# A change to a kernel

A Trainium2 kernel in raw Bass. Each change is traced through the code before it is run; then its result is given, and at the end why.

## The inputs

From the reference program:

~~~python
kernel_name = 'mk_vit_tower_d1_tok_img1024_r4_b8dba6'
~~~

The reference program's inputs, by name, type and shape:

~~~text
x: float32 [32, 3, 112, 112]
L0_tok_W: float32 [256, 768]
L0_tok_b: float32 [256]
L0_attn_WQ: float32 [1024, 256]
L0_attn_bQ: float32 [1024]
L0_attn_WK: float32 [1024, 256]
L0_attn_bK: float32 [1024]
L0_attn_WV: float32 [1024, 256]
L0_attn_bV: float32 [1024]
L0_attn_WO: float32 [256, 1024]
L0_attn_bO: float32 [256]
L0_attn_Wg: float32 [1024, 256]
L0_attn_bg: float32 [1024]
L0_attn_alpha_logit: float32 [16, 64]
L0_attn_ln_gamma: float32 [256]
L0_attn_ln_beta: float32 [256]
L0_ffn_gate_w: float32 [32, 256]
L0_ffn_gate_bias: float32 [32]
L0_ffn_w_gate: float32 [32, 128, 256]
L0_ffn_w_up: float32 [32, 128, 256]
L0_ffn_w_down: float32 [32, 256, 128]
L0_ffn_sh_gate: float32 [256, 256]
L0_ffn_sh_up: float32 [256, 256]
L0_ffn_sh_down: float32 [256, 256]
~~~

## The kernel

This version passes the check below. Parts that the changes do not touch are left out, as marked.

~~~python
from contextlib import ExitStack
import concourse.bass as bass
from concourse import mybir
ALU = mybir.AluOpType
ACT = mybir.ActivationFunctionType
AX = mybir.AxisListType
F32 = mybir.dt.float32
F32R = mybir.dt.float32r
P = 128
IMAGES, SEQ, D = 32, 49, 256
PATCH_D = 768
HEADS, D_HEAD = 16, 64
D_INNER = HEADS * D_HEAD
EXPERTS, SHARED, TOP_GROUPS, ROUTE_SCALE = 32, 2, 4, 2.5
ROUTE_GROUPS = 8
EPS = 1e-5
TOKENS = IMAGES * SEQ
GT = 2 * SEQ
GROUPS = 4
BT = GROUPS * GT
BLOCKS = TOKENS // BT
KD = D // P
KP = PATCH_D // P
CH = D_INNER // P
STARTS = (0, 9, 17, 25, 33, 41)
LENS = (9, 8, 8, 8, 8, 8)
HALF = 4
MIN_DECAY = 1e-8
QOFF = [2 * s for s in STARTS]
ENDS = [2 * (s + n) for s, n in zip(STARTS, LENS)]
KOFF = [sum(ENDS[:j]) for j in range(len(ENDS))]
KCOLS = sum(ENDS)
POWERS = SEQ + HALF
STEPS = 2 * BLOCKS
PAIRS = (EXPERTS + SHARED) // 2
# ... lines 36 to 44 stand in the diff
        def sem(name):
            return ctx.enter_context(nc.semaphore(name))
        bank = [ctx.enter_context(nc.psum_tensor(f"bank{i}", [P, 512], F32)) for i in range(8)]
        xn = [sb("xn_hi", KD * TOKENS, F32R), sb("xn_lo", KD * TOKENS, F32R)]
        mov = sb("moving_parts", 2 * CH * BT, F32R)
        wbuf = [sb("weights_even", 2 * PAIR_COLS, F32R), sb("weights_odd", 2 * PAIR_COLS, F32R)]
        w_edge = sb("weights_tok_out", 2 * CH * D, F32R)
        og = sb("gated_heads", CH * TOKENS)
        token_store = sb("token_store", BLOCKS * GROUPS * D)
        raw = sb("weights_raw", 2 * PAIR_COLS)
# ... lines 55 to 69 stand in the diff
        q_dec, at = cut(work, at, 2 * BT)
        k_dec, at = cut(work, at, GROUPS * KCOLS)
        probs, at = cut(work, at, 2 * BT)
        v_ch, at = cut(work, at, BT)
        v_tok, at = cut(work, at, GROUPS * P)
        gate, at = cut(work, at, BT)
# ... lines 76 to 78 left out
                 for j in range(len(ENDS))]
        at = 0
        y_ch, at = cut(work, at, KD * BT)
# ... lines 82 to 94 stand in the diff
        patch_raw[1] = og[:, 3584:3584 + KP * BT]
        h_ch, at = cut(og, at, KD * BT)
        x2_tok, at = cut(og, at, GROUPS * D)
        z_tok, at = cut(og, at, GROUPS * D)
        xn_ch, at = cut(og, at, KD * BT)
# ... lines 100 to 102 left out
        at = 0
        silu_g, weighted, hidden, comb = [], [], [], []
        for e in range(2):
            t, at = cut(og, at, BT)
            silu_g.append(t)
            t, at = cut(og, at, BT)
            weighted.append(t)
            t, at = cut(og, at, BT)
            hidden.append(t)
        for k in range(2):
            t, at = cut(og, at, 2 * BT)
            comb.append(t)
        def og_at(c, b):
            return og[:, bass.ds(c * TOKENS + b * BT, BT)]
        def xn_at(part, k, b):
            return xn[part][:, k * TOKENS + b * BT:k * TOKENS + (b + 1) * BT]
# ... lines 119 to 121 left out
            return token_store[:, b * GROUPS * D + m * BT:b * GROUPS * D + (m + 1) * BT]
        def mov_at(part, c):
# ... lines 124 to 139 stand in the diff
        sd = small[0:GT, 36:36 + GROUPS]
        rstd = small[0:GT, 40:40 + GROUPS]
# ... lines 142 to 150 left out
        s_consts_in = sem("consts_in")
# ... lines 152 to 155 left out
        s_patch_lo_odd = sem("patch_lo_odd")
        s_chunk_split = sem("chunk_split")
# ... lines 158 to 164 stand in the diff
        s_weighted_done = sem("weighted_done")
        s_added = sem("added")
# ... lines 167 to 187 left out
        s_masked = sem("masked")
# ... lines 189 to 202 left out
        s_exp_done = sem("exp_done")
        s_x3_turned = sem("x3_turned")
        s_x3_copied = sem("x3_copied")
        s_logits = sem("logits")
        s_comb_done = sem("comb_done")
        s_comb_turned = sem("comb_turned")
        s_pair0_split = sem("pair0_split")
        s_x3_hi = sem("x3_hi")
# ... lines 211 to 231 left out
        s_r_step = sem("r_step")
# ... lines 233 to 243 left out
        def _(sp):
            def load_patches(b):
                for i in range(KP // 2):
                    cols = slice(2 * i * BT, 2 * (i + 1) * BT)
                    sp.dma_start(patch_raw[b % 2][:, cols], patches[:, b, cols]).then_inc(s_patch_in[b % 2][i], 16)
            load_patches(0)
            sp.dma_start(par[:, :], params).then_inc(s_params_in, 16)
# ... lines 251 to 257 stand in the diff
                sp.dma_start(raw[:, c * CHUNK_COLS:(c + 1) * CHUNK_COLS], w_qkvg[c]).then_inc(s_chunk_in[c], 16)
            sp.dma_start(raw[:, 2 * CHUNK_COLS:3 * CHUNK_COLS], w_o[0]).then_inc(s_wo_in, 16)
            for b in range(2, BLOCKS):
                sp.wait_ge(s_patch_hi, KP * (b - 1))
                sp.wait_ge(s_patch_lo, KP + (b - 2) * KP // 2)
                if b == 3:
                    sp.wait_ge(s_patch_lo_odd, KP // 2)
                load_patches(b)
            with sp.Fori(0, CH // 2 - 1) as q:
                for w in range(2):
                    sp.wait_ge(s_chunk_split, 4 * q + 2 * (w + 1))
                    sp.dma_start(raw[:, w * CHUNK_COLS:(w + 1) * CHUNK_COLS],
                                 w_qkvg[bass.ds(2 * q + 2 + w, 1)].rearrange("a p n -> p (a n)")
                                 ).then_inc(s_chunk_in[w], 16)
            sp.wait_ge(s_wo_split, 2)
            sp.dma_start(raw[:, 2 * CHUNK_COLS:3 * CHUNK_COLS], w_o[1]).then_inc(s_wo_in, 16)
            sp.wait_ge(s_wo_split, 4)
# ... lines 275 to 288 stand in the diff
            def load_weights_after_split(p, w):
                sp.wait_ge(s_wsplit_hi, 3 * p)
                sp.wait_ge(s_wsplit_lo, 3 * p)
                load_weights(p, w)
# ... lines 293 to 312 stand in the diff
            with sp.Fori(1, PAIRS // 2 - 1) as q:
                for w in (1, 0):
# ... lines 315 to 319 left out
            for b in range(BLOCKS):
                sp.wait_ge(s_added, BLOCKS * (PAIRS - 1) + b + 1)
                sp.dma_start(out[:, b, :], token_store[:, b * GROUPS * D:b * GROUPS * D + KD * BT]
                             ).then_inc(s_out_done, 16)
            sp.wait_ge(s_out_done, 16 * BLOCKS)
        @block.tensor
        def _(pe):
            def three_pass(dst, terms):
                for k, (wh, wl, xh, xl, first, last) in enumerate(terms):
                    pe.matmul(dst, wl, xh, start=first, stop=False)
                    pe.matmul(dst, wh, xh, start=False, stop=False)
                    mm = pe.matmul(dst, wh, xl, start=False, stop=last)
                return mm
            def patch_project(b, chunks):
                if b >= 2 and 0 in chunks:
                    pe.wait_ge(s_h_copied, 2 * (b - 1))
                for k in chunks:
# ... lines 337 to 346 left out
                    for m in range(KD):
                        cols = slice(k * D + m * P, k * D + (m + 1) * P)
                        mm = three_pass(bank[6 * (b % 2) + m][:, 0:BT], [
                            (tok_hi[:, cols], tok_lo[:, cols], mov_at(0, k), mov_at(1, k), k == 0, k == KP - 1)])
                    mm.then_inc(s_patch_used, 1)
            def turn_tokens(src, done):
                for g in range(GROUPS):
                    for m in range(KD):
                        mm = pe.transpose(bank[2 + g // 2][0:GT, (g % 2) * D + m * P:(g % 2) * D + (m + 1) * P],
                                          src[:, m * BT + g * GT:m * BT + (g + 1) * GT], ident[:, :])
                mm.then_inc(done, 1)
            def turn_channels(src, first_bank, done):
                for m in range(KD):
                    for g in range(GROUPS):
                        mm = pe.transpose(bank[first_bank + m][:, g * GT:(g + 1) * GT],
                                          src[0:GT, g * D + m * P:g * D + (m + 1) * P], ident[0:GT, 0:GT])
                mm.then_inc(done, 1)
# ... lines 364 to 368 left out
            def turn_z(b):
                pe.wait_ge(s_z_done, b + 1)
                if b >= 1:
# ... lines 372 to 378 stand in the diff
                if b >= 1:
                    turn_z(b - 1)
                patch_project(b + 1, range(2, KP))
            def project(c, b, it, w, first=False, mats=range(MATS)):
# ... lines 383 to 386 left out
                for m in mats:
                    if not first:
                        pe.wait_ge((s_k_scaled, s_q_scaled, s_v_copied, s_gated)[m], it)
                    cols = [slice((m * KD + k) * P, (m * KD + k + 1) * P) for k in range(KD)]
                    three_pass(bank[m][:, 0:BT], [
                        (hi[:, cols[k]], lo[:, cols[k]], xn_at(0, k, b), xn_at(1, k, b), k == 0, k == KD - 1)
                        for k in range(KD)]).then_inc(ready[m], 1)
            def turn_values(it, first=False):
# ... lines 395 to 397 left out
                for g in range(GROUPS):
                    mm = pe.transpose(bank[4][0:GT, g * P:(g + 1) * P], v_ch[:, g * GT:(g + 1) * GT], ident[:, :])
                mm.then_inc(s_v_turned, 1)
            def score(it):
                pe.wait_ge(s_k_scaled, it + 1)
                pe.wait_ge(s_q_scaled, it + 1)
                pe.wait_ge(s_masked, 2 * it + 2)
                for g in range(GROUPS):
                    dst = bank[6 + g // 2][:, (g % 2) * 2 * GT:(g % 2 + 1) * 2 * GT].rearrange(
                        "p (h t) -> p h t", h=2)
                    for j in range(len(ENDS)):
                        mm = pe.matmul(dst[0:ENDS[j], :, QOFF[j]:QOFF[j] + 2 * LENS[j]], k_dec[j][:, g, :],
                                       q_dec[:, :, g * GT + QOFF[j]:g * GT + QOFF[j] + 2 * LENS[j]],
                                       start=True, stop=True)
                    if g % 2:
                        mm.then_inc(s_scores, 1)
            def mix_values(it):
                pe.wait_ge(s_v_ready, it + 1)
                pe.wait_ge(s_og_done, it + 1)
                for g in range(GROUPS):
                    if g % 2 == 0:
                        pe.wait_ge(s_masked, 2 * it + g // 2 + 3)
                    for h in range(2):
                        mm = pe.matmul(bank[5][h * D_HEAD:(h + 1) * D_HEAD, g * GT:(g + 1) * GT],
                                       v_tok[0:GT, g, h * D_HEAD:(h + 1) * D_HEAD],
                                       probs[0:GT, (2 * g + h) * GT:(2 * g + h + 1) * GT], start=True, stop=True)
                mm.then_inc(s_pv, 1)
# ... lines 425 to 447 left out
            def out_project(b, chunks=range(CH)):
                if 0 in chunks:
                    if b == 0:
                        pe.wait_ge(s_wo_split, 4)
                        pe.wait_ge(s_k_scaled, STEPS * CH // 2)
                        pe.wait_ge(s_q_scaled, STEPS * CH // 2)
                    else:
                        pe.wait_ge(s_y_copied, 2 * b)
                for k in chunks:
                    if b == 0:
                        pe.wait_ge(s_og_first, 2 * (k + 1))
                    else:
                        pe.wait_ge(s_og_hi, CH * (b - 1) + k + 1)
                        pe.wait_ge(s_og_lo, CH * (b - 1) + k + 1)
                    for m in range(KD):
                        cols = slice(k * D + m * P, k * D + (m + 1) * P)
                        mm = three_pass(bank[m][:, 0:BT], [
                            (wo_hi[:, cols], wo_lo[:, cols], mov_at(0, k), mov_at(1, k), k == 0, k == CH - 1)])
                    mm.then_inc(s_og_used, 1)
            def turn_y(b):
                pe.wait_ge(s_y_copied, 2 * (b + 1))
                if b == 0:
                    pe.wait_ge(s_v_copied, STEPS * CH // 2)
                    pe.wait_ge(s_gated, STEPS * CH // 2)
# ... lines 472 to 474 left out
            def turn_h2(b):
                pe.wait_ge(s_h2_done, 2 * (b + 1))
# ... lines 477 to 519 stand in the diff
                else:
                    pe.wait_ge(s_wsplit_hi, 3 * p)
                    pe.wait_ge(s_wsplit_lo, 3 * p)
                pe.wait_ge(s_x3_hi, 2 * (b + 1))
                pe.wait_ge(s_x3_lo, b + 1)
                hi, lo = weight_parts(wbuf[w], PAIR_COLS)
                for e in range(2):
                    if first and e == 1:
                        pe.wait_ge(s_h2_done, 2 * BLOCKS)
                    for gu, (ready, free) in enumerate(((s_g_ready, s_silu_done), (s_u_ready, s_hidden_done))):
                        if not first:
                            pe.wait_ge(free, 2 * n - 1 + e)
                        cols = [slice(e * 3 * D + k * D + gu * P, e * 3 * D + k * D + gu * P + P) for k in range(KD)]
                        three_pass(bank[2 * e + gu][:, 0:BT], [
                            (hi[:, cols[k]], lo[:, cols[k]], xn_at(0, k, b), xn_at(1, k, b), k == 0, k == KD - 1)
                            for k in range(KD)]).then_inc(ready, 1)
            def expert_down(b, n, w, early=False):
# ... lines 537 to 539 left out
                for e in range(2):
# ... lines 541 to 543 left out
                    for m in range(KD):
                        cols = slice(e * 3 * D + KD * D + m * P, e * 3 * D + KD * D + (m + 1) * P)
                        mm = three_pass(bank[4 + 2 * (b % 2) + m][:, 0:BT],
                                        [(hi[:, cols], lo[:, cols], x_hi, x_lo, e == 0, e == 1)])
                mm.then_inc(s_y_ready, 1)
            def pair_steps(p, w, last=False):
                for b in range(BLOCKS):
# ... lines 551 to 553 left out
                    elif not last:
                        expert_up(p + 1, 0, n + 1, 1 - w)
# ... lines 556 to 577 stand in the diff
                pair_steps(2 * q + 2, 0)
            pair_steps(PAIRS - 2, 1)
            pair_steps(PAIRS - 1, 0, last=True)
        @block.vector
        def _(dve):
# ... lines 583 to 635 left out
            for b in range(BLOCKS):
# ... lines 637 to 645 left out
                dve.tensor_scalar(ve, mv[:, :, 1], EPS, None, ALU.add).then_inc(s_veps, 1)
# ... lines 647 to 653 left out
                dve.tensor_tensor(r2, rstd, rstd, ALU.mult).then_inc(s_rstd, 1)
                dve.wait_ge(s_rstd, 3 * b + 2)
                dve.tensor_tensor(r2, r2, mv[:, :, 1], ALU.mult).then_inc(s_rstd, 1)
                dve.wait_ge(s_rstd, 3 * b + 3)
                dve.tensor_scalar(ve2, r2, EPS, None, ALU.add).then_inc(s_v2, 1)
                dve.wait_ge(s_x2_done, b + 1)
                for g in range(GROUPS):
                    ins = dve.tensor_tensor(res(b)[:, g * D:(g + 1) * D], two_banks(2, g),
# ... lines 662 to 677 left out
            dve.memset(bank[6][:, :], 0.0).then_inc(s_masked, 1)
            dve.memset(bank[7][:, :], 0.0).then_inc(s_masked, 1)
            biases = par[:, PB + 2 * CH:PB + 4 * CH].rearrange("p (m c) -> p m c", m=2)
            def fetch_biases(c, w):
                dve.tensor_scalar(bias_now[w].rearrange("p (m o) -> p m o", o=1), biases[:, :, bass.ds(c, 1)],
                                  1.0, None, ALU.mult).then_inc(s_bias_ready, 1)
            def scale_keys(c, it):
                dve.wait_ge(s_k_proj, it + 1)
                src = bank[0][:, 0:BT].rearrange("p (g t) -> p g t", g=GROUPS)
                for j in range(len(ENDS)):
                    table = tab_k[:, bass.ds(c * KCOLS + KOFF[j], ENDS[j])]
                    ins = dve.scalar_tensor_tensor(
# ... lines 690 to 693 left out
            def scale_queries(c, it):
                dve.wait_ge(s_q_proj, it + 1)
                for h in range(2):
                    rows = slice(h * D_HEAD, (h + 1) * D_HEAD)
                    ins = dve.scalar_tensor_tensor(
# ... lines 699 to 704 left out
            def mask_scores(it):
                for k in range(2):
                    dve.wait_ge(s_scores, 2 * it + k + 1)
                    dve.tensor_tensor(
# ... lines 709 to 711 left out
                        ALU.mult).then_inc(s_masked, 1)
            def gate_heads(c, b, it):
                dve.wait_ge(s_pv, it + 1)
                dve.wait_ge(s_gated, it + 1)
                dve.tensor_tensor(og_at(c, b), bank[5][:, 0:BT], gate, ALU.mult).then_inc(s_og_done, 1)
            def turn(q, last=False):
                for u in range(STEPS):
                    it = STEPS * q + u
                    mask_scores(it)
                    if not (last and u == STEPS - 1):
# ... lines 722 to 726 left out
                    if u % BLOCKS == 0 and not (last and w == 1):
# ... lines 728 to 734 left out
            turn(CH // 2 - 1, last=True)
            rs = [0]
            def r_op(ins):
# ... lines 738 to 801 stand in the diff
            def norm(b):
                dve.wait_ge(s_y_turned, b + 1)
                for k in range(2):
                    ins = dve.tensor_tensor(h2_tok[0:GT, k * 2 * D:(k + 1) * 2 * D], bank[2 + k][0:GT, :],
                                            res(b)[:, k * 2 * D:(k + 1) * 2 * D], ALU.add)
# ... lines 807 to 816 left out
                dve.tensor_scalar(ve, mv[:, :, 1], EPS, None, ALU.add).then_inc(s_veps2, 1)
# ... lines 818 to 820 left out
                for g in range(GROUPS):
                    ins = dve.tensor_scalar(x3_tok[0:GT, g * D:(g + 1) * D], h2_tok[0:GT, g * D:(g + 1) * D],
                                            mv[:, g, 0:1], rstd_n[:, g:g + 1], ALU.subtract, ALU.mult)
                ins.then_inc(s_x3_done, 1)
# ... lines 825 to 833 stand in the diff
                    if shared:
                        dve.wait_ge(s_silu_done, 2 * n + e + 1)
# ... lines 836 to 839 left out
                    dve.tensor_tensor(hidden[e], bank[2 * e + 1][:, 0:BT], silu_g[e] if shared else weighted[e],
                                      ALU.mult).then_inc(s_hidden_done, 1)
# ... lines 842 to 851 left out
            def add_down(b, n, again=True):
                dve.wait_ge(s_y_ready, n + 1)
                if again:
                    dve.wait_ge(s_added, n - BLOCKS + 1)
                for m in range(KD):
# ... lines 857 to 872 stand in the diff
                    n = BLOCKS * p + b
                    hidden_units(b, n)
                    if b < 3 and not last:
                        split_third(p, b, w)
                    add_down((b - 1) % BLOCKS, n - 1, again=not (after_shared and b == 0))
            pair(1, 1, after_shared=True)
            pair(2, 0)
            with dve.Fori(1, PAIRS // 2 - 1) as q:
                pair(2 * q + 1, 1)
                pair(2 * q + 2, 0)
            pair(PAIRS - 2, 1)
            pair(PAIRS - 1, 0, last=True)
            add_down(BLOCKS - 1, BLOCKS * PAIRS - 1)
        @block.scalar
        def _(act):
# ... lines 888 to 890 left out
            def split_patch(b, k):
# ... lines 892 to 894 left out
                act.activation(mov_at(0, k), patch_raw[b % 2][:, k * BT:(k + 1) * BT],
                               ACT.Copy).then_inc(s_patch_hi, 1)
            for k in range(KP):
                act.wait_ge(s_tokw_in[k // 2], 16)
                act.activation(tok_hi[:, k * D:(k + 1) * D], tok_raw[:, k * D:(k + 1) * D],
                               ACT.Copy).then_inc(s_tokw_hi, 1)
                split_patch(0, k)
            act.wait_ge(s_params_in, 16)
            act.activation(decay[:, 0:CH], par[:, PLOGIT:PLOGIT + CH], ACT.Exp, scale=-1.0).then_inc(s_decay_e, 1)
# ... lines 904 to 939 left out
            def step(c, it, w):
                act.wait_ge(s_v_proj, it + 1)
                act.wait_ge(s_bias_ready, c + 1)
                act.activation(v_ch, bank[2][:, 0:BT], ACT.Identity,
                               bias=bias_now[w][:, 0:1]).then_inc(s_v_copied, 1)
                act.wait_ge(s_v_turned, it + 1)
                act.activation(v_tok[0:GT, :, :].rearrange("p g c -> p (g c)"), bank[4][0:GT, :],
                               ACT.Copy).then_inc(s_v_ready, 1)
                act.wait_ge(s_g_proj, it + 1)
                act.wait_ge(s_og_done, it + 1)
                act.activation(gate, bank[3][:, 0:BT], ACT.Silu,
                               bias=bias_now[w][:, 1:2]).then_inc(s_gated, 1)
            with act.Fori(0, CH // 2) as q:
                for u in range(STEPS):
                    step(2 * q + u // BLOCKS, STEPS * q + u, u // BLOCKS)
            def split_heads(b, chunks):
                for k in chunks if b < BLOCKS else ():
                    act.wait_ge(s_og_used, CH * (b - 1) + k + 1)
# ... lines 958 to 968 stand in the diff
                    act.wait_ge(s_y_turned, b)
                for m in range(KD):
                    act.activation(y_ch[:, m * BT:(m + 1) * BT], bank[m][:, 0:BT], ACT.Identity,
                                   bias=par[:, PBO + m:PBO + m + 1]).then_inc(s_y_copied, 1)
# ... lines 973 to 1009 stand in the diff
                    act.wait_ge(s_g_ready, 2 * n + e + 1)
                    if not first:
                        act.wait_ge(s_hidden_done, 2 * n - 1 + e)
                    act.activation(silu_g[e], bank[2 * e][:, 0:BT], ACT.Silu).then_inc(s_silu_done, 1)
            def high_parts(b, n):
                for e in range(2):
                    act.wait_ge(s_hidden_done, 2 * n + e + 1)
                    act.activation(mov_at(b % 2, 2 * e), hidden[e], ACT.Copy).then_inc(s_hid_hi, 1)
            def split_third(p, b, w, first=False):
# ... lines 1019 to 1024 left out
                        act.wait_ge(s_y_ready, BLOCKS * p)
                cols = slice(b * 2 * D, (b + 1) * 2 * D)
                hi, lo = weight_parts(wbuf[1 - w], PAIR_COLS)
# ... lines 1028 to 1057 stand in the diff
                pair(2 * q + 2, 0)
            pair(PAIRS - 2, 1)
            pair(PAIRS - 1, 0, last=True)
        @block.gpsimd
        def _(pool):
            def split_chunk(w, cols):
                hi, lo = weight_parts(wbuf[w], cols)
                src = raw[:, w * cols:(w + 1) * cols]
                return hi, lo, src
            def split_weights(hi, lo, src, done, count):
                pool.tensor_copy(hi, src).then_inc(done, 1)
                pool.wait_ge(done, count + 1)
                pool.tensor_tensor(lo, src, hi.bitcast(F32), ALU.subtract).then_inc(done, 1)
# ... lines 1071 to 1095 left out
            def first_heads(k):
                pool.wait_ge(s_og_done, BLOCKS * k + 2)
                src = og[:, k * TOKENS:k * TOKENS + BT]
                pool.tensor_copy(mov_at(0, k), src).then_inc(s_og_first, 1)
                pool.wait_ge(s_og_first, 2 * k + 1)
                pool.tensor_tensor(mov_at(1, k), src, mov_at(0, k).bitcast(F32), ALU.subtract).then_inc(
# ... lines 1102 to 1115 left out
            pool.wait_ge(s_g_proj, STEPS * CH // 2)
            split_weights(*split_chunk(0, PAIR_COLS), s_pair0_split, 0)
            def split_heads(b, chunks):
                for k in chunks:
                    pool.wait_ge(s_og_hi, CH * (b - 1) + k + 1)
                    pool.tensor_tensor(mov_at(1, k), og[:, k * TOKENS + b * BT:k * TOKENS + (b + 1) * BT],
                                       mov_at(0, k).bitcast(F32), ALU.subtract).then_inc(s_og_lo, 1)
            def experts_input(b):
                pool.wait_ge(s_x3_hi, 2 * (b + 1))
                pool.wait_ge(s_x3_copied, 2 * (b + 1))
                low_part(b, x3_ch, s_x3_lo)
# ... lines 1127 to 1136 stand in the diff
                    pool.wait_ge(s_hid_hi, 2 * b + e + 1)
                    pool.tensor_tensor(mov_at(b % 2, 2 * e + 1), hidden[e], mov_at(b % 2, 2 * e).bitcast(F32),
# ... lines 1139 to 1146 left out
            with pool.Fori(1, PAIRS) as p:
                for b in range(BLOCKS):
                    n = BLOCKS * p + b
                    pool.wait_ge(s_comb_in[b % 2], 64 * (p - 1) + 32 * (b // 2 + 1))
                    for e in range(2):
                        pool.wait_ge(s_silu_done, 2 * n + e + 1)
                        pool.wait_ge(s_hidden_done, 2 * n - 1 + e)
                        pool.tensor_tensor(weighted[e], silu_g[e], comb[b % 2][:, e * BT:(e + 1) * BT],
                                           ALU.mult).then_inc(s_weighted_done, 1)
# ... lines 1156 to 1163 left out
def kernel(**inputs):
# ... lines 1165 to 1176 left out
    mats = np.stack([a[f"L0_attn_{n}"] for n in ("WK", "WQ", "WV", "Wg")])
    w_qkvg = mats.reshape(MATS, CH, P, KD, P).transpose(1, 4, 0, 3, 2).reshape(CH, P, CHUNK_COLS)
    w_o = chunked(a["L0_attn_WO"].T).reshape(P, 2, CH * D // 2).transpose(1, 0, 2)
    I = 128
    gates = np.concatenate([a["L0_ffn_sh_gate"].reshape(SHARED, I, D), a["L0_ffn_w_gate"]])
    ups = np.concatenate([a["L0_ffn_sh_up"].reshape(SHARED, I, D), a["L0_ffn_w_up"]])
    downs = np.concatenate([a["L0_ffn_sh_down"].reshape(D, SHARED, I).transpose(1, 0, 2), a["L0_ffn_w_down"]])
    E = EXPERTS + SHARED
    gu = np.stack([gates, ups], 1).reshape(E, 2, I, KD, P).transpose(0, 4, 3, 1, 2).reshape(E, P, KD * D)
    w_ffn = np.concatenate([gu, downs.transpose(0, 2, 1)], 2)
    w_ffn = w_ffn.reshape(PAIRS, 2, P, 3 * D).transpose(0, 2, 1, 3).reshape(PAIRS, P, PAIR_COLS)
    def column(v):
        return v.reshape(-1, P).T
    params = np.concatenate([column(a[f"L0_attn_{n}"]) for n in ("bK", "bQ", "bV", "bg")]
                            + [column(a["L0_attn_alpha_logit"].reshape(-1)), column(a["L0_tok_b"]),
                               column(a["L0_attn_bO"]), column(a["L0_attn_ln_gamma"]),
                               column(a["L0_attn_ln_beta"])], 1)
# ... lines 1194 to 1211 stand in the diff
    got = r.results[0]["out_ch"].reshape(P, BLOCKS, KD, BT).transpose(1, 3, 2, 0).reshape(TOKENS, D)
    y = np.empty_like(got)
    y[order] = got
    return y.reshape(IMAGES, SEQ, D)
~~~

## The check

Each version is built for the chip and then run in the instruction-level simulator with its race detector on. The run must end, and the outputs must be finite and agree with the reference within bounds. A version can fail by a data race, a semaphore race, a deadlock, NaN or inf, wrong values, a read of memory that it has not written, or a refusal by the build. The simulator fills memory that was never written with NaN and refuses most reads of bytes that still belong to an earlier tile.

## Change 1, to the kernel above

~~~diff
--- before.py
+++ after.py
@@ -36,9 +36,11 @@
 MATS = 4
 PAIR_COLS = 2 * 3 * D
 CHUNK_COLS = MATS * KD * P
+GE = 2 * GROUPS * EXPERTS
+GG = 2 * GROUPS * ROUTE_GROUPS
 PB, PLOGIT, PTOKB, PBO, PGAMMA, PBETA, PCOLS = 0, 32, 40, 42, 44, 46, 48
 def build(nc, patches, w_tok, w_qkvg, w_o, w_ffn, params, w_route, b_route, ident_d, causal_d,
-          before_d, comb_rows, out):
+          comb_rows, out):
     with ExitStack() as ctx:
         def sb(name, cols, dt=F32, rows=P):
             return ctx.enter_context(nc.sbuf_tensor(name, [rows, cols], dt))
@@ -55,15 +57,14 @@
         par = sb("channel_params", PCOLS)
         ident = sb("identity", P)
         causal = sb("causal", GT)
-        before = sb("before", ROUTE_GROUPS * ROUTE_GROUPS)
         route_w = sb("route_w", KD * EXPERTS)
         route_b = sb("route_b", EXPERTS)
         decay = sb("decay", 2 * CH)
         tab_q = sb("powers_q", CH * GT)
         tab_k = sb("powers_k", CH * KCOLS)
-        work = sb("work", 2 * BT + GROUPS * KCOLS + 2 * BT + BT + GROUPS * P + BT + 656)
+        work = sb("work", 2 * BT + GROUPS * KCOLS + 2 * BT + BT + GROUPS * P + BT)
         small = sb("small", 96)
-        rt = sb("router", 11 * GROUPS * EXPERTS + 2 * GROUPS * ROUTE_GROUPS)
+        rt = sb("router", 7 * GE + 9 * GG + 4 * GROUPS)
         def cut(t, at, n):
             return t[:, at:at + n], at + n
         at = 0
@@ -82,13 +83,8 @@
         h2_tok, at = cut(work, at, GROUPS * D)
         x3_tok, at = cut(work, at, GROUPS * D)
         x3_ch, at = cut(work, at, KD * BT)
-        cmp1, at = cut(work, at, GROUPS * ROUTE_GROUPS ** 2)
-        cmp2, at = cut(work, at, GROUPS * ROUTE_GROUPS ** 2)
-        cmp1, cmp2 = cmp1[0:GT, :], cmp2[0:GT, :]
-        comb_sb = [None, None]
-        for k in range(2):
-            comb_sb[k], at = cut(work, at, BT)
-            comb_sb[k] = comb_sb[k][0:EXPERTS, :]
+        comb_sb, at = cut(work, at, BT)
+        comb_sb = comb_sb[0:2 * EXPERTS, :]
         at = CH * TOKENS // 2
         patch_raw = [None, None]
         patch_raw[0], at = cut(og, at, KP * BT)
@@ -124,16 +120,12 @@
             return mov[:, (part * CH + c) * BT:(part * CH + c + 1) * BT]
         def rview(at, n):
             return rt[0:GT, at:at + n]
-        GE, GG = GROUPS * EXPERTS, GROUPS * ROUTE_GROUPS
-        r_score, r_choice = rview(0, GE), rview(GE, GE)
-        r_a, r_b, r_c = rview(2 * GE, GE), rview(3 * GE, GE), rview(4 * GE, GE)
-        comb_tok = [rview(5 * GE, GE), rview(8 * GE + 2 * GG, GE)]
-        r_exp = [rview(9 * GE + 2 * GG, GE), rview(10 * GE + 2 * GG, GE)]
-        r_max, r_min = rview(6 * GE, 2 * GG), rview(6 * GE + 2 * GG, 2 * GG)
-        r_gs, r_sel, r_t0, r_t1 = (rview(7 * GE + i * GG, GG) for i in range(4))
-        r_top = rview(8 * GE, GG)
-        r_sum = rview(8 * GE + GG, GROUPS)
-        r_inv = rview(8 * GE + GG + GROUPS, GROUPS)
+        r_exp, r_score, r_choice, r_a, r_b, r_c, comb_tok = (rview(i * GE, GE) for i in range(7))
+        r_max, r_min = rview(7 * GE, 2 * GG), rview(7 * GE + 2 * GG, 2 * GG)
+        r_gs, r_t0, r_t1, r_gtop, r_top = (rview(7 * GE + (4 + i) * GG, GG) for i in range(5))
+        r_sel = r_t1
+        r_sum = rview(7 * GE + 9 * GG, 2 * GROUPS)
+        r_inv = rview(7 * GE + 9 * GG + 2 * GROUPS, 2 * GROUPS)
         stat = small[0:GT, 0:GROUPS * 6].rearrange("p (g n) -> p g n", g=GROUPS)
         mv = small[0:GT, 24:24 + GROUPS * 2].rearrange("p (g n) -> p g n", g=GROUPS)
         ve = small[0:GT, 32:32 + GROUPS]
@@ -158,7 +150,7 @@
         s_wo_split = sem("wo_split")
         s_pair_in = [sem("pair_in_even"), sem("pair_in_odd")]
         s_comb_kept = sem("comb_kept")
-        s_stored = [sem("stored_even"), sem("stored_odd")]
+        s_stored = sem("stored")
         s_comb_in = [sem("comb_in_even"), sem("comb_in_odd")]
         s_wsplit_hi = sem("wsplit_hi")
         s_wsplit_lo = sem("wsplit_lo")
@@ -251,7 +243,6 @@
             load_patches(1)
             sp.dma_start(ident[:, :], ident_d).then_inc(s_consts_in, 16)
             sp.dma_start(causal[0:GT, :], causal_d).then_inc(s_consts_in, 16)
-            sp.dma_start(before[0:GT, :], before_d).then_inc(s_consts_in, 16)
             sp.dma_start(route_w[:, :], w_route).then_inc(s_consts_in, 16)
             sp.dma_start(route_b[0:GT, :], b_route.broadcast_to([GT, EXPERTS])).then_inc(s_consts_in, 16)
             for c in range(2):
@@ -275,14 +266,14 @@
             sp.wait_ge(s_chunk_split, 2 * CH)
             for p in range(2):
                 sp.dma_start(raw[:, p * PAIR_COLS:(p + 1) * PAIR_COLS], w_ffn[p]).then_inc(s_pair_in[p], 16)
-            def store_comb(b):
-                sp.wait_ge(s_comb_kept, b + 1)
-                sp.dma_start(comb_rows[:, b * BT:(b + 1) * BT], comb_sb[b % 2]).then_inc(s_stored[b % 2], 16)
+            def store_comb(i):
+                sp.wait_ge(s_comb_kept, i + 1)
+                sp.dma_start(comb_rows[2 * i * EXPERTS:2 * (i + 1) * EXPERTS, :], comb_sb).then_inc(s_stored, 16)
             def load_comb(pair, b):
                 for e in range(2):
                     sp.dma_start(comb[b % 2][:, e * BT:(e + 1) * BT],
-                                 comb_rows[bass.ds(2 * (pair - 1) + e, 1), b * BT:(b + 1) * BT
-                                           ].broadcast_to([P, BT])).then_inc(s_comb_in[b % 2], 16)
+                                 comb_rows[bass.ds(b * EXPERTS + 2 * (pair - 1) + e, 1), :].broadcast_to([P, BT])
+                                 ).then_inc(s_comb_in[b % 2], 16)
             def load_weights(p, w):
                 sp.dma_start(raw[:, w * PAIR_COLS:(w + 1) * PAIR_COLS],
                              w_ffn[bass.ds(p + 2, 1)].rearrange("a p n -> p (a n)")).then_inc(s_pair_in[w], 16)
@@ -293,20 +284,17 @@
             sp.wait_ge(s_pair0_split, 2)
             load_weights(0, 0)
             store_comb(0)
-            store_comb(1)
             sp.wait_ge(s_og_lo, CH * (BLOCKS - 1))
-            for b in range(2):
-                sp.wait_ge(s_stored[b], 16)
-                load_comb(1, b)
-            store_comb(2)
+            sp.wait_ge(s_stored, 16)
+            load_comb(1, 0)
+            load_comb(1, 1)
             def comb_ahead(p, blocks):
                 for b in blocks:
                     sp.wait_ge(s_weighted_done, 2 * (BLOCKS * (p - 1) + b + 1))
                     load_comb(p + (b + 2) // BLOCKS, (b + 2) % BLOCKS)
             load_weights_after_split(1, 1)
-            store_comb(3)
-            for b in range(2):
-                sp.wait_ge(s_stored[b], 16 * 2)
+            store_comb(1)
+            sp.wait_ge(s_stored, 16 * 2)
             comb_ahead(1, range(BLOCKS))
             load_weights_after_split(2, 0)
             comb_ahead(2, range(BLOCKS))
@@ -372,7 +360,7 @@
                     pe.wait_ge(s_xn_done, b)
                 turn_channels(z_tok, 4, s_z_turned)
             patch_project(0, range(KP))
-            pe.wait_ge(s_consts_in, 16 * 5)
+            pe.wait_ge(s_consts_in, 16 * 4)
             for b in range(BLOCKS - 1):
                 patch_project(b + 1, range(2))
                 turn_h(b)
@@ -477,43 +465,42 @@
                 if b == 0:
                     pe.wait_ge(s_v_ready, STEPS * CH // 2)
                     pe.wait_ge(s_og_done, STEPS * CH // 2 + 1)
-                    pe.wait_ge(s_masked, STEPS * CH + 2)
                 else:
                     pe.wait_ge(s_acc_set, 2 * b)
                 turn_channels(h2_tok, 4, s_h2_turned)
+            def turn_x3(b):
                 pe.wait_ge(s_x3_done, b + 1)
-                if b >= 1:
+                if b == 0:
+                    pe.wait_ge(s_masked, STEPS * CH + 2)
+                else:
                     pe.wait_ge(s_exp_done, b)
-                if b >= 2:
-                    pe.wait_ge(s_comb_kept, b - 1)
                 turn_channels(x3_tok, 6, s_x3_turned)
             def route(b):
                 pe.wait_ge(s_x3_copied, 2 * (b + 1))
+                pe.wait_ge(s_x3_hi, 2 * (b + 1))
                 for g in range(GROUPS):
                     for m in range(KD):
                         mm = pe.matmul(bank[6][0:GT, g * EXPERTS:(g + 1) * EXPERTS],
                                        x3_ch[:, m * BT + g * GT:m * BT + (g + 1) * GT],
                                        route_w[:, m * EXPERTS:(m + 1) * EXPERTS], start=m == 0, stop=m == KD - 1)
                 mm.then_inc(s_logits, 1)
-            def turn_comb(b, place=7):
-                pe.wait_ge(s_comb_done, b + 1)
-                for g in range(GROUPS):
-                    mm = pe.transpose(bank[place][0:EXPERTS, g * GT:(g + 1) * GT],
-                                      comb_tok[b % 2][:, g * EXPERTS:(g + 1) * EXPERTS], ident[0:GT, 0:GT])
+            def turn_comb(i):
+                pe.wait_ge(s_comb_done, i + 1)
+                for g in range(GROUPS):
+                    mm = pe.transpose(bank[7][0:2 * EXPERTS, g * GT:(g + 1) * GT],
+                                      comb_tok[:, 2 * g * EXPERTS:2 * (g + 1) * EXPERTS], ident[0:GT, 0:GT])
                 mm.then_inc(s_comb_turned, 1)
             out_project(0)
             for b in range(BLOCKS - 1):
                 turn_y(b)
+                out_project(b + 1, range(2))
                 if b >= 1:
                     route(b - 1)
-                out_project(b + 1, range(2))
-                if b >= 2:
-                    turn_comb(b - 2)
-                out_project(b + 1, range(2, 6))
+                out_project(b + 1, range(2, 4))
                 turn_h2(b)
-                out_project(b + 1, range(6, CH))
+                out_project(b + 1, range(4, CH))
+                turn_x3(b)
             turn_y(BLOCKS - 1)
-            route(BLOCKS - 2)
             def expert_up(p, b, n, w, first=False):
                 if isinstance(p, int) and p == 0:
                     pe.wait_ge(s_pair0_split, 2)
@@ -556,22 +543,24 @@
                     expert_down(b, n, w)
             pe.wait_ge(s_y_copied, 2 * BLOCKS)
             expert_up(0, 0, 0, 0, first=True)
-            turn_comb(BLOCKS - 3)
+            route(BLOCKS - 2)
             turn_h2(BLOCKS - 1)
+            turn_x3(BLOCKS - 1)
             expert_up(0, 1, 1, 0)
             route(BLOCKS - 1)
             pe.wait_ge(s_acc_set, 2 * BLOCKS)
             expert_down(0, 0, 0, early=True)
+            turn_comb(0)
             expert_up(0, 2, 2, 0)
             pe.wait_ge(s_exp_done, BLOCKS)
+            pe.wait_ge(s_comb_kept, 1)
             expert_down(1, 1, 0, early=True)
             expert_up(0, 3, 3, 0)
             expert_down(2, 2, 0)
             pe.wait_ge(s_added, 2)
-            turn_comb(BLOCKS - 2)
+            turn_comb(1)
             expert_up(1, 0, BLOCKS, 1)
-            turn_comb(BLOCKS - 1, place=6)
-            pe.wait_ge(s_comb_kept, BLOCKS)
+            pe.wait_ge(s_comb_kept, 2)
             expert_down(3, 3, 0)
             with pe.Fori(0, PAIRS // 2 - 1) as q:
                 pair_steps(2 * q + 1, 1)
@@ -738,64 +727,55 @@
                 rs[0] += 1
                 ins.then_inc(s_r_step, 1)
                 dve.wait_ge(s_r_step, rs[0])
+            LOW, HIGH = -3e38, 3e38
             quad = r_choice.rearrange("p (n a) -> p n a", a=4)
-            def route_groups(b):
-                score3 = r_score.rearrange("p (g e) -> p g e", g=GROUPS)
-                choice3 = r_choice.rearrange("p (g e) -> p g e", g=GROUPS)
-                dve.wait_ge(s_exp_done, b + 1)
-                if b >= 1:
-                    dve.wait_ge(s_comb_done, b)
-                r_op(dve.tensor_scalar(r_a, r_exp[b % 2], 1.0, None, ALU.add))
+            def best_marked(out, top, src, n):
+                for g in range(2 * GROUPS):
+                    ins = dve.match_replace(out[:, g * n:(g + 1) * n], top[:, g * 8:(g + 1) * 8],
+                                            src[:, g * n:(g + 1) * n], LOW)
+                return ins
+            def route_groups(i):
+                score3 = r_score.rearrange("p (g e) -> p g e", e=EXPERTS)
+                choice3 = r_choice.rearrange("p (g e) -> p g e", e=EXPERTS)
+                dve.wait_ge(s_exp_done, 2 * (i + 1))
+                if i >= 1:
+                    dve.wait_ge(s_comb_done, i)
+                r_op(dve.tensor_scalar(r_a, r_exp, 1.0, None, ALU.add))
                 r_op(dve.reciprocal(r_score, r_a))
                 r_op(dve.tensor_tensor(choice3, score3, route_b[0:GT, :].rearrange("p (o e) -> p o e", o=1)
-                                       .broadcast_to([GT, GROUPS, EXPERTS]), ALU.add))
+                                       .broadcast_to([GT, 2 * GROUPS, EXPERTS]), ALU.add))
                 mx = r_max.rearrange("p (n a) -> p n a", a=2)
                 mn = r_min.rearrange("p (n a) -> p n a", a=2)
-                r_op(dve.tensor_tensor(mx, quad[:, :, 0:4:2], quad[:, :, 1:4:2], ALU.max))
+                dve.tensor_tensor(mx, quad[:, :, 0:4:2], quad[:, :, 1:4:2], ALU.max)
                 r_op(dve.tensor_tensor(mn, quad[:, :, 0:4:2], quad[:, :, 1:4:2], ALU.min))
-                r_op(dve.tensor_tensor(r_gs, mx[:, :, 0], mx[:, :, 1], ALU.max))
-                r_op(dve.tensor_tensor(r_t0, mx[:, :, 0], mx[:, :, 1], ALU.min))
+                dve.tensor_tensor(r_gs, mx[:, :, 0], mx[:, :, 1], ALU.max)
+                dve.tensor_tensor(r_t0, mx[:, :, 0], mx[:, :, 1], ALU.min)
                 r_op(dve.tensor_tensor(r_t1, mn[:, :, 0], mn[:, :, 1], ALU.max))
                 r_op(dve.tensor_tensor(r_t0, r_t0, r_t1, ALU.max))
                 r_op(dve.tensor_tensor(r_gs, r_gs, r_t0, ALU.add))
-                mine = r_gs.rearrange("p (n o) -> p n o", o=1).broadcast_to([GT, GG, ROUTE_GROUPS])
-                c1, c2 = (c.rearrange("p (n j) -> p n j", j=ROUTE_GROUPS) for c in (cmp1, cmp2))
-                for g in range(GROUPS):
-                    n0 = g * ROUTE_GROUPS
-                    theirs = r_gs[:, n0:n0 + ROUTE_GROUPS].rearrange("p (o j) -> p o j", o=1).broadcast_to(
-                        [GT, ROUTE_GROUPS, ROUTE_GROUPS])
-                    dve.tensor_tensor(c1[:, n0:n0 + ROUTE_GROUPS, :], theirs, mine[:, n0:n0 + ROUTE_GROUPS, :],
-                                      ALU.is_gt)
-                    ins = dve.tensor_tensor(c2[:, n0:n0 + ROUTE_GROUPS, :], theirs,
-                                            mine[:, n0:n0 + ROUTE_GROUPS, :], ALU.is_equal)
+                for g in range(2 * GROUPS):
+                    ins = dve.max(r_gtop[:, g * 8:(g + 1) * 8], r_gs[:, g * 8:(g + 1) * 8])
                 r_op(ins)
-                r_op(dve.tensor_tensor(cmp2.rearrange("p (g n) -> p g n", g=GROUPS),
-                                       cmp2.rearrange("p (g n) -> p g n", g=GROUPS),
-                                       before[0:GT, :].rearrange("p (o n) -> p o n", o=1).broadcast_to(
-                                           [GT, GROUPS, ROUTE_GROUPS * ROUTE_GROUPS]), ALU.mult))
-                r_op(dve.tensor_tensor(cmp1, cmp1, cmp2, ALU.add))
-                r_op(dve.tensor_reduce(r_sel, c1, AX.X, ALU.add))
-                r_op(dve.tensor_scalar(r_sel, r_sel, TOP_GROUPS - 0.5, None, ALU.is_lt))
+                r_op(dve.memset(r_gtop.rearrange("p (n j) -> p n j", j=8)[:, :, TOP_GROUPS:8], HIGH))
+                r_op(best_marked(r_sel, r_gtop, r_gs, ROUTE_GROUPS))
+                r_op(dve.tensor_tensor(r_sel, r_sel, r_gs, ALU.not_equal))
                 r_op(dve.tensor_tensor(quad, quad, r_sel.rearrange("p (n o) -> p n o", o=1).broadcast_to(
                     [GT, GG, 4]), ALU.mult))
                 r_op(dve.tensor_scalar(r_b, r_choice, 0.0, None, ALU.add))
-            def route_experts(b):
-                for g in range(GROUPS):
+            def route_experts(i):
+                for g in range(2 * GROUPS):
                     ins = dve.max(r_top[:, g * 8:(g + 1) * 8], r_b[:, g * EXPERTS:(g + 1) * EXPERTS])
                 r_op(ins)
-                for g in range(GROUPS):
-                    ins = dve.match_replace(r_c[:, g * EXPERTS:(g + 1) * EXPERTS], r_top[:, g * 8:(g + 1) * 8],
-                                            r_b[:, g * EXPERTS:(g + 1) * EXPERTS], -3e38)
-                r_op(ins)
+                r_op(best_marked(r_c, r_top, r_b, EXPERTS))
                 r_op(dve.tensor_tensor(r_c, r_c, r_b, ALU.not_equal))
                 r_op(dve.tensor_tensor(r_a, r_c, r_score, ALU.mult))
-                r_op(dve.tensor_reduce(r_sum, r_a.rearrange("p (g e) -> p g e", g=GROUPS), AX.X, ALU.add))
+                r_op(dve.tensor_reduce(r_sum, r_a.rearrange("p (g e) -> p g e", e=EXPERTS), AX.X, ALU.add))
                 r_op(dve.tensor_scalar(r_sum, r_sum, 1e-20, None, ALU.add))
                 r_op(dve.reciprocal(r_inv, r_sum))
-                if b >= 2:
-                    dve.wait_ge(s_comb_turned, b - 1)
-                for g in range(GROUPS):
-                    ins = dve.tensor_scalar(comb_tok[b % 2][:, g * EXPERTS:(g + 1) * EXPERTS],
+                if i >= 1:
+                    dve.wait_ge(s_comb_turned, i)
+                for g in range(2 * GROUPS):
+                    ins = dve.tensor_scalar(comb_tok[:, g * EXPERTS:(g + 1) * EXPERTS],
                                             r_a[:, g * EXPERTS:(g + 1) * EXPERTS], r_inv[:, g:g + 1], ROUTE_SCALE,
                                             ALU.mult, ALU.mult)
                 ins.then_inc(s_comb_done, 1)
@@ -825,9 +805,8 @@
             norm(0)
             for b in range(1, BLOCKS):
                 norm(b)
-                if b < BLOCKS - 1:
-                    route_groups(b - 1)
-                    route_experts(b - 1)
+                if b == BLOCKS - 2:
+                    route_groups(0)
             def hidden_units(b, n, shared=False, first=False):
                 for e in range(2):
                     dve.wait_ge(s_u_ready, 2 * n + e + 1)
@@ -857,16 +836,15 @@
                     ins = dve.tensor_tensor(acc(b, m), bank[4 + 2 * (b % 2) + m][:, 0:BT], acc(b, m), ALU.add)
                 ins.then_inc(s_added, 1)
             hidden_units(0, 0, shared=True, first=True)
-            route_groups(BLOCKS - 2)
+            route_experts(0)
             hidden_units(1, 1, shared=True)
-            route_experts(BLOCKS - 2)
+            route_groups(1)
             dve.wait_ge(s_acc_set, 2 * BLOCKS)
             add_down(0, 0, again=False)
             hidden_units(2, 2, shared=True)
-            route_groups(BLOCKS - 1)
+            route_experts(1)
             add_down(1, 1, again=False)
             hidden_units(3, 3, shared=True)
-            route_experts(BLOCKS - 1)
             add_down(2, 2, again=False)
             def pair(p, w, last=False, after_shared=False):
                 for b in range(BLOCKS):
@@ -958,11 +936,11 @@
                     act.wait_ge(s_og_done, STEPS * CH // 2 + 1)
                     act.activation(mov_at(0, k), og[:, k * TOKENS + b * BT:k * TOKENS + (b + 1) * BT],
                                    ACT.Copy).then_inc(s_og_hi, 1)
-            def keep_comb(b, place=7):
-                act.wait_ge(s_comb_turned, b + 1)
-                if b >= 2:
-                    act.wait_ge(s_stored[b % 2], 16)
-                act.activation(comb_sb[b % 2], bank[place][0:EXPERTS, 0:BT], ACT.Copy).then_inc(s_comb_kept, 1)
+            def keep_comb(i):
+                act.wait_ge(s_comb_turned, i + 1)
+                if i >= 1:
+                    act.wait_ge(s_stored, 16 * i)
+                act.activation(comb_sb, bank[7][0:2 * EXPERTS, 0:BT], ACT.Copy).then_inc(s_comb_kept, 1)
             def copy_y(b):
                 act.wait_ge(s_og_used, CH * (b + 1))
                 if b >= 1:
@@ -973,37 +951,41 @@
             def root(b):
                 act.wait_ge(s_veps2, b + 1)
                 act.activation(sd, ve, ACT.Sqrt).then_inc(s_std3, 1)
-            def copy_h2_x3(b):
+            def copy_h2(b):
                 act.wait_ge(s_h2_turned, b + 1)
                 for m in range(KD):
                     act.activation(acc(b, m), bank[4 + m][:, 0:BT], ACT.Copy).then_inc(s_acc_set, 1)
+            def copy_x3(b):
                 act.wait_ge(s_x3_turned, b + 1)
                 if b >= 1:
                     act.wait_ge(s_x3_lo, b)
                     act.wait_ge(s_logits, b)
                 for m in range(KD):
-                    act.activation(xn_at(0, m, b), bank[6 + m][:, 0:BT], ACT.Copy).then_inc(s_x3_hi, 1)
                     act.activation(x3_ch[:, m * BT:(m + 1) * BT], bank[6 + m][:, 0:BT], ACT.Copy).then_inc(
                         s_x3_copied, 1)
+                for m in range(KD):
+                    act.activation(xn_at(0, m, b), bank[6 + m][:, 0:BT], ACT.Copy).then_inc(s_x3_hi, 1)
             def route_exp(b):
                 act.wait_ge(s_logits, b + 1)
                 if b >= 2:
-                    act.wait_ge(s_comb_done, b - 1)
-                act.activation(r_exp[b % 2], bank[6][0:GT, 0:GE], ACT.Exp, scale=-1.0).then_inc(s_exp_done, 1)
+                    act.wait_ge(s_r_step, 1)
+                act.activation(r_exp.rearrange("p (g b e) -> p g b e", g=GROUPS, b=2)[:, :, b % 2, :],
+                               bank[6][0:GT, 0:GROUPS * EXPERTS].rearrange("p (g e) -> p g e", g=GROUPS),
+                               ACT.Exp, scale=-1.0).then_inc(s_exp_done, 1)
             split_heads(1, range(CH - 1))
             copy_y(0)
             split_heads(1, range(CH - 1, CH))
             for b in range(BLOCKS - 1):
-                split_heads(b + 2, range(4))
+                split_heads(b + 2, range(2))
+                if b >= 1:
+                    route_exp(b - 1)
+                split_heads(b + 2, range(2, 3))
                 root(b)
-                if b >= 2:
-                    keep_comb(b - 2)
-                split_heads(b + 2, range(4, 6))
-                copy_h2_x3(b)
-                split_heads(b + 2, range(6, CH - 1))
+                copy_h2(b)
+                split_heads(b + 2, range(3, CH - 1))
                 copy_y(b + 1)
                 split_heads(b + 2, range(CH - 1, CH))
-                route_exp(b)
+                copy_x3(b)
             root(BLOCKS - 1)
             def silu_gates(n, first=False):
                 for e in range(2):
@@ -1028,30 +1010,30 @@
                 act.activation(hi[:, cols], raw[:, (1 - w) * PAIR_COLS:(2 - w) * PAIR_COLS][:, cols],
                                ACT.Copy).then_inc(s_wsplit_hi, 1)
             silu_gates(0, first=True)
-            keep_comb(BLOCKS - 3)
+            route_exp(BLOCKS - 2)
+            copy_h2(BLOCKS - 1)
             high_parts(0, 0)
-            copy_h2_x3(BLOCKS - 1)
+            copy_x3(BLOCKS - 1)
             split_third(0, 0, 0, first=True)
             silu_gates(1)
             route_exp(BLOCKS - 1)
             high_parts(1, 1)
             split_third(0, 1, 0)
+            keep_comb(0)
             silu_gates(2)
             high_parts(2, 2)
             split_third(0, 2, 0)
             silu_gates(3)
             high_parts(3, 3)
-            keep_comb(BLOCKS - 2)
-            def pair(p, w, last=False, comb_left=False):
+            keep_comb(1)
+            def pair(p, w, last=False):
                 for b in range(BLOCKS):
                     n = BLOCKS * p + b
                     silu_gates(n)
-                    if b == 0 and comb_left:
-                        keep_comb(BLOCKS - 1, place=6)
                     high_parts(b, n)
                     if b < 3 and not last:
                         split_third(p, b, w)
-            pair(1, 1, comb_left=True)
+            pair(1, 1)
             pair(2, 0)
             with act.Fori(1, PAIRS // 2 - 1) as q:
                 pair(2 * q + 1, 1)
@@ -1127,10 +1109,8 @@
             split_heads(1, range(CH))
             for b in range(BLOCKS - 1):
                 if b + 2 < BLOCKS:
-                    split_heads(b + 2, range(6))
+                    split_heads(b + 2, range(CH))
                 experts_input(b)
-                if b + 2 < BLOCKS:
-                    split_heads(b + 2, range(6, CH))
             next_hi, next_lo = weight_parts(wbuf[1], PAIR_COLS)
             for b in range(BLOCKS):
                 for e in range(2):
@@ -1194,18 +1174,17 @@
     image = np.concatenate([[i] * ln for ln in LENS for i in range(2)])
     time = np.concatenate([np.arange(s0, s0 + ln) for s0, ln in zip(STARTS, LENS) for i in range(2)])
     causal = ((image[:, None] == image[None]) & (time[:, None] <= time[None])).astype(np.float32)
-    before = np.tile((np.arange(8)[None] < np.arange(8)[:, None]).astype(np.float32).reshape(1, 64), (GT, 1))
     arrays = {
         "patches": patches, "w_tok": w_tok, "w_qkvg": w_qkvg, "w_o": w_o, "w_ffn": w_ffn, "params": params,
         "w_route": chunked(a["L0_ffn_gate_w"].T).reshape(P, KD * EXPERTS),
         "b_route": a["L0_ffn_gate_bias"].reshape(1, EXPERTS),
-        "identity": np.eye(P, dtype=np.float32), "causal_order": causal, "group_order": before,
+        "identity": np.eye(P, dtype=np.float32), "causal_order": causal,
     }
     nc = _bacc.Bacc("TRN2", target_bir_lowering=False, num_devices=1)
     args, arrays = [], {k: f(v) for k, v in arrays.items()}
     for name, v in arrays.items():
         args.append(nc.dram_tensor("in_" + name, v.shape, _mybir.dt.from_np(v.dtype), kind="ExternalInput").ap())
-    args.append(nc.dram_tensor("comb_dram", (EXPERTS, TOKENS), F32, kind="Internal").ap())
+    args.append(nc.dram_tensor("comb_dram", (BLOCKS * EXPERTS, BT), F32, kind="Internal").ap())
     args.append(nc.dram_tensor("out_ch", (P, BLOCKS, KD * BT), F32, kind="ExternalOutput").ap())
     build(nc, *args)
     r = _run(nc, [{"in_" + k: v for k, v in arrays.items()}], core_ids=[0])
~~~

### Trace

1. Hunks in order.
- Constants: GE becomes 256, GG 64; `before_d` is dropped.
- SBUF: `before` is removed, `work` loses 656 columns, `rt` becomes `7 * GE + 9 * GG + 4 * GROUPS`. `comb_sb` becomes one tile of 64 rows and the router views are re-cut.
- `s_stored` becomes one semaphore, and one constant load goes.
- SP: two `store_comb` calls, with `comb_rows` now [128, 392].
- PE: the `s_consts_in` wait falls to 64; `turn_x3` is split from `turn_h2`; `route` and `turn_comb` move; bank 7 holds both combs.
- DVE: routing covers two blocks per call, and group choice uses `max`, `memset` and `match_replace`.
- ACT: `copy_h2`, `copy_x3`, `route_exp` and `keep_comb` are reordered.
- Pool: `split_heads` comes before `experts_input`.
- Host: arrays and the DRAM shape.

2. Space, in fp32 columns. xn 6272, mov 6272, wbuf 6144, w_edge 4096, og 12544, token_store 4096, raw 3072: 42496.
The rest: par 48, ident 128, causal 98, route_w 64, route_b 32, decay 16, tab_q 784, tab_k 8·348 = 2784, work 4256, small 96, rt 1792+576+16 = 2384: 10690.
The total is 53186 columns, or 212744 bytes. The Trainium skill's SBUF page gives about 208 KiB usable, which is 212992. It fits, narrowly. Only causal (392 bytes) is not a multiple of 64, so even padding to 64 would add only 56 bytes. An allocation in a left-out line could upset this, but none is printed.

3. Does the re-cut `work` hold its views? Attention: 784+1392+784+392+512+392 = 4256, exact. Later: y_ch 784, h2_tok 1024, x3_tok 1024, x3_ch 784, comb_sb 392 give 4008. In `rt`, r_max and r_min take 4 GG, five GG views end at 9 GG, and the two 8-column sums fill the rest. No overlap except `r_sel = r_t1`; r_t1's last reader, the max into r_t0, is awaited by `r_op` before r_sel is written.

4. Layout of combs. `route_exp` writes (g, b%2, e) into r_exp, [98, 4, 32] on both sides. `turn_comb` takes 64 columns per g, so bank 7's row is (b%2)·32+e. The store places it at DRAM row 64i+(b%2)·32+e = 32b+e. The load reads `b * EXPERTS + 2 * (pair - 1) + e`. These agree for b = 0 and b = 3.

5. Group choice. `max` over 8 gives sorted values; slots 4..7 become 3e38; `match_replace` then marks only four with LOW, and `not_equal` gives 1 there. Ties mark one occurrence per listed value, as the old index order did if the first is taken. Values of 3e38 match nothing. All operands are fp32 in SBUF. Each dependent operation follows an `r_op` wait. The unwaited pairs (mx with mn; r_gs, r_t0 with r_t1) do not read each other. The last one's increment stands for the earlier ones on a queue that the skill's PSUM page calls strict FIFO for VectorE; FIFO alone is not completion. Its DVE page adds that a next operation waits for the pipe unless it is not held, and all of these start at partition 0 with similar sizes. The last of each group follows the one before in a single streaming pipe, so its write ends later.

6. Loop, PE and ACT, b=0. PE: turn_y(0), chunks 0..1, 2..3, turn_h2(0), chunks 4..7, turn_x3(0) (s_masked 66 = 2 + 64). ACT: split 0..1, 2, root(0), copy_h2(0), split 3..6, copy_y(1), split 7, copy_x3(0). Chunk 3 of out_project(1) needs only the heads split before the loop. copy_y(1) needs og_used 16, which PE reaches before turn_x3(0). No cycle.

7. b=1. PE route(0) waits `s_x3_copied` 2 and `s_x3_hi` 2. ACT gave both at the end of b=0, so bank 6 is free. ACT route_exp(0) waits logits 1 and comes after split chunks 0..1, which PE finishes before route(0). turn_x3(1) waits exp_done 1. copy_x3(1) waits x3_lo 1 and logits 1. Pool gives x3_lo 1 after split_heads(2), whose last og_hi (16) ACT issues before copy_x3(0). Closed; b=2 repeats it with route(1).

8. Are h2_tok and x3_tok overwritten too early? `norm(b)` waits only y_turned b+1 in the printed lines. turn_y(b) follows turn_h2(b-1) and turn_x3(b-1) on PE, and the tensor page says matmuls start and end in program order. Closed, for norm(3) too.

9. DVE: `route_groups(0)` sits between norm(2) and norm(3) and waits exp_done 2. route_exp(1) precedes root(2) on ACT, and norm(2) already needed root(2). It cannot block.

10. Besides `s_logits` 3, `route_exp(2)` waits only `s_r_step` 1. Could a left-out `r_op` in norm meet this early? Even so, ACT first did root(3), which waits veps2 4 from norm(3), issued after route_groups(0) had waited for its read of r_exp. The overwrite is ordered either way.

11. Tail. PE: up(0), route(2), turn_h2(3), turn_x3(3) (exp_done 3), up(1), route(3), down(0), turn_comb(0), up(2). ACT: silu(0), route_exp(2), copy_h2(3), high(0), copy_x3(3), split_third, silu(1), route_exp(3), high(1), split_third, keep_comb(0). DVE: hidden(0), experts(0), hidden(1), groups(1) (exp_done 4), add(0), hidden(2), experts(1), add(1), hidden(3), add(2). Each wait points to work already earlier in the other lists. turn_comb(0) writes bank 7 after route(3) waited x3_hi 8.

12. Banks 6 and 7. down(1) writes both after exp_done 4 and comb_kept 1. turn_comb(1) waits added 2 and comb_done 2; experts(1) precedes add(1), so both arrive. down(3) waits comb_kept 2. keep_comb(1) needs stored 16, from SP's store_comb(0), which needs only comb_kept 1. comb_tok's rewrite waits comb_turned 1.

13. SP: after stored 16 it loads blocks 0 and 1, waits for split 3, then store_comb(1), stored 32 and comb_ahead. The second store is issued only after 16 was seen, so one semaphore never has two DMAs in flight. Blocks 2 and 3 are loaded only after stored 32. The og_lo 24 wait still guards the og columns.

14. Constants: four DMAs give 64, and the PE wait is 64. Whether a left-out DVE line waits on s_consts_in cannot be seen; the one printed waiter was adjusted.

15. Forecast: no fault found. The riskiest new access is the single r_exp rewritten by route_exp(2), closed by root(3)'s wait as well as s_r_step. The remaining doubt is the thin SBUF margin, unmatched values in `match_replace`, and the left-out waits. A pass is expected.

Verdict before the run: it passes the check (chance of passing: 83 in 100).

### Result

The version passed the check.

## Why change 1 passed

A near version failed with a data race:

~~~text
PsumBankConflict: PSUM bank conflict (core 0): PE WRITE(bank6) and the earlier Activation READ(bank6) both use PSUM bank 6, partitions 0-31, and nothing orders them: the earlier instruction is Activation instruction #188 and engine PE is only synchronized with Activation instructions through #187.
Prior Instruction I-5514 : ACT Activation out=[dt.float32r@xn_hi_set:[[3136, 128], [1, 392]]] in=[dt.float32@bank6_set:[[512, 128], [1, 392]], 0, 1, 0] func=ActivationFunctionType.Copy  update:S[x3_hi]++1
[cut]
~~~

From that version to this one:

~~~diff
--- before.py
+++ after.py
@@ -478,4 +478,5 @@
             def route(b):
                 pe.wait_ge(s_x3_copied, 2 * (b + 1))
+                pe.wait_ge(s_x3_hi, 2 * (b + 1))
                 for g in range(GROUPS):
                     for m in range(KD):
~~~

The place most easily broken is bank 6 between `copy_x3` and `route`. The earlier kernel interleaved the ACT copies per `m`, the `xn_at` copy and then the `x3_ch` copy, so the second `s_x3_copied` increment came from the last reader. The change issues both `x3_ch` copies first and both `xn_at` copies after them. `s_x3_copied` can now reach `2 * (b + 1)` while ACT still has to read bank 6 for `xn_at(0, 0, b)`, and `route(b)` writes `bank[6][0:GT, ...]`.

The added `pe.wait_ge(s_x3_hi, 2 * (b + 1))` makes PE wait for those reads too. The near version lacks only this line. Its message names an ACT Copy from `bank6_set` to `xn_hi_set` with `update:S[x3_hi]++1`, instruction #188, and says PE is synchronized only through #187. #187 is likely the second `x3_ch` copy and the PE write likely a matmul of `route(0)`; the printed part does not name them.

The rule comes from the message and from the Trainium skill's PSUM page: two engines on one bank and 32-partition quadrant must be ordered. By that page an unordered overlap raises an error on trn2 and can return wrong data; the near version on a chip is not run.

The trace in hindsight. The forecast was right. Step 7 decided it: "PE route(0) waits `s_x3_copied` 2 and `s_x3_hi` 2" and "so bank 6 is free". Both counts recompute from `2 * (b + 1)` at b = 0. The trace did not say that the new copy order makes the second wait necessary, and step 15 put the main risk on r_exp instead.

The recount confirms 53186 columns and 212744 bytes. The pass settles for this build and simulator the open doubts of steps 2, 5, 10 and 14: space, the `match_replace` handling on this input, and the left-out waits. Step 5's completion order within unwaited DVE groups was inferred; a simulator pass does not settle it for a chip.

To carry over. When copies out of one PSUM bank are reordered, check which copy now reads the bank last, and that the engine rewriting the bank waits for that copy's semaphore rather than the one that used to come last.
